# A change to a kernel

A Trainium2 kernel in Tile for eight cores. Each change is traced through the code before it is run; then its result is given, and at the end why.

## The inputs

From the reference program:

~~~python
kernel_name = 'mk_seq_preln_d1_jaxref_r8_c0f5d7'
_drawn_inputs = setup_float32
def setup_float32(seed: int=0):
    np.random.seed(seed)
    _w = jnp.asarray
    def _L0_attn_setup():
        import jax, jax.numpy as jnp
        import numpy as np
        EPS = 1e-08
        def log_g(x):
            return jnp.where(x >= 0, jnp.log(jax.nn.relu(x) + 0.5 + EPS), -jax.nn.softplus(-x) + EPS)
        key = jax.random.key(0)
        k_x, k_w = jax.random.split(key)
        B, S, D, H = (8, 512, 128, 128)
        x_t = jax.random.normal(k_x, (B, S, D), dtype=jnp.float32)
        std = np.sqrt(2.0 / (5.0 * (3 * H)))
        W = jax.random.normal(k_w, (3 * H, D), dtype=jnp.float32) * std
        return {'x_t': x_t, 'W': W}
    _L0_attn_in = _L0_attn_setup()
    def _L0_ffn_setup():
        import jax, jax.numpy as jnp
        import numpy as np
        B, S, D, E, F = (2, 256, 128, 8, 512)
        key = jax.random.key(0)
        k1, k2, k3, k4 = jax.random.split(key, 4)
        x = jax.random.normal(k1, (B, S, D), dtype=jnp.float32)
        gate_w = jax.random.normal(k2, (E, D), dtype=jnp.float32) * 0.02
        w1 = jax.random.normal(k3, (E, D, F), dtype=jnp.float32) * 0.02
        w2 = jax.random.normal(k4, (E, F, D), dtype=jnp.float32) * 0.02
        return {'x': x, 'gate_w': gate_w, 'w1': w1, 'w2': w2}
    _L0_ffn_in = _L0_ffn_setup()
    _d = {'L0_attn_x_t': _L0_attn_in['x_t'], 'L0_attn_W': _L0_attn_in['W'], 'L0_ffn_gate_w': _L0_ffn_in['gate_w'], 'L0_ffn_w1': _L0_ffn_in['w1'], 'L0_ffn_w2': _L0_ffn_in['w2']}
    _x0 = _d['L0_attn_x_t']
    _d['L0_attn_x_t'] = jax.random.normal(jax.random.fold_in(jax.random.key(0), 1), (16, 256, 128), dtype=_x0.dtype)
    del _x0
    return _d
def setup_float32(seed=0):
    import zlib
    import numpy as np
    out = dict(_drawn_inputs(seed))
    spreads = {}
    factors = {}
    for name, (base, spread) in spreads.items():
        noise = np.random.default_rng([zlib.crc32(name.encode()), seed]).standard_normal(out[name].shape)
        drawn = base * np.exp(spread * noise) if base else spread * noise
        out[name] = jnp.asarray(drawn.astype(out[name].dtype))
    for name, factor in factors.items():
        out[name] = (out[name] * factor).astype(out[name].dtype)
    return out
def setup_inputs():
    return {k: jnp.asarray(v).astype(jnp.bfloat16) for k, v in setup_float32(0).items()}
~~~

## The kernel

This version passes the check below.

~~~python
import concourse.bass as bass
from concourse import mybir
from concourse.libnrt import PhysicalAddress
from concourse.replica_groups import get_dma_mask_from_physical, logical_to_physical_core_id
AF = mybir.ActivationFunctionType
OP = mybir.AluOpType
AX = mybir.AxisListType
BF = mybir.dt.bfloat16
F16 = mybir.dt.float16
F32 = mybir.dt.float32
U32 = mybir.dt.uint32
I32 = mybir.dt.int32
ET = mybir.EngineType
B, S, D, E, F = 16, 256, 128, 8, 512
T = 4
C = 64
NS = E * C
NX = D + E + 1
LN_EPS = 1e-05
EPS = 1e-08
def mask_to_root(arm, r):
    base = arm.logical - arm.logical % 8
    node = arm.node_id_4
    return get_dma_mask_from_physical(logical_to_physical_core_id(base + r, node), logical_to_physical_core_id(base, node))
def input_shard_spec():
    return {"L0_attn_x_t": (("core_a", "core_b", "hbm"), None, None)}
def kernel(tc, ins, outs):
    nc = tc.nc
    out = outs[0]
    x_in = ins["L0_attn_x_t"]
    w_in = ins["L0_attn_W"]
    gw_in = ins["L0_ffn_gate_w"]
    w1_in = ins["L0_ffn_w1"]
    w2_in = ins["L0_ffn_w2"]
    with (
        tc.sbuf_pool(name="const", bufs=1) as cp,
        tc.sbuf_pool(name="work", bufs=4) as wp,
        tc.tile_pool(name="psa", bufs=3, space=bass.MemoryType.PSUM) as psa,
        tc.tile_pool(name="psb", bufs=2, space=bass.MemoryType.PSUM) as psb,
        tc.tile_pool(name="psr", bufs=1, space=bass.MemoryType.PSUM) as psr,
        tc.tile_pool(name="psx", bufs=2, space=bass.MemoryType.PSUM) as psx,
    ):
        x = cp.tile([128, 2, 2, D], BF, name="x")
        w = cp.tile([128, 3, D], BF, name="w")
        gw = cp.tile([E, D], BF, name="gw")
        xv = x_in[:, :, :].rearrange("b (p j) d -> b p j d", j=2)
        nc.sync.dma_start(out=x[:, 0], in_=xv[0])
        nc.scalar.dma_start(out=x[:, 1], in_=xv[1])
        nc.sync.dma_start(out=w[:], in_=w_in[:, :].rearrange("(c p) d -> p c d", p=128))
        nc.scalar.dma_start(out=gw[:], in_=gw_in[:, :])
        w1 = cp.tile([128, E, F], BF, name="w1")
        w2 = cp.tile([128, E, 4, D], BF, name="w2")
        for e in range(0, E, 4):
            nc.sync.dma_start(out=w1[:, e : e + 4], in_=w1_in[e : e + 4, :, :].rearrange("e d f -> d e f"))
            nc.sync.dma_start(out=w2[:, e : e + 4], in_=w2_in[e : e + 4, :, :].rearrange("e (p c) d -> p e c d", c=4))
        eps = cp.tile([128, 1], F32, name="eps")
        mhalf = cp.tile([128, 2], F32, name="mhalf")
        onesb = cp.tile([128, 128], BF, name="onesb")
        many = cp.tile([128, 128], BF, name="many")
        ident = cp.tile([128, 128], BF, name="ident")
        identh = cp.tile([128, 128], F16, name="identh")
        aug = cp.tile([128, 2, NX], F32, name="aug")
        tri = cp.tile([128, 128], BF, name="tri")
        iota8 = cp.tile([128, 2, E], F32, name="iota8")
        base = cp.tile([1, 2, E], BF, name="base")
        iotas = cp.tile([128, NS], F16, name="iotas")
        iotap = cp.tile([128, 4], F32, name="iotap")
        every = [cp.tile([128, 8, 2, D], BF, name=f"every{b}") for b in range(2)]
        nc.vector.memset(onesb[:], 1.0)
        nc.vector.memset(eps[:], LN_EPS)
        nc.vector.memset(many[:], 128.0)
        nc.vector.memset(mhalf[:], -0.5)
        for i in range(2):
            nc.vector.memset(aug[:, i, D + E : NX], (-1.0 if i == 0 else 1.0) / D)
        nc.gpsimd.affine_select(out=ident[:], in_=onesb[:], compare_op=OP.is_equal, fill=0.0, base=0,
                                pattern=[[-1, 128]], channel_multiplier=1)
        nc.gpsimd.affine_select(out=tri[:], in_=onesb[:], compare_op=OP.is_gt, fill=0.0, base=0,
                                pattern=[[1, 128]], channel_multiplier=-1)
        nc.gpsimd.iota(iota8[:], pattern=[[0, 2], [1, E]], base=0, channel_multiplier=0, allow_small_or_imprecise_dtypes=True)
        nc.gpsimd.iota(base[:], pattern=[[0, 2], [C, E]], base=0, channel_multiplier=0, allow_small_or_imprecise_dtypes=True)
        nc.gpsimd.iota(iotas[:], pattern=[[1, NS]], base=0, channel_multiplier=0, allow_small_or_imprecise_dtypes=True)
        nc.gpsimd.iota(iotap[:], pattern=[[2 * C, 4]], base=0, channel_multiplier=1, allow_small_or_imprecise_dtypes=True)
        for b in range(2):
            nc.gpsimd.memset(every[b][:].bitcast(F32), 0.0)
        nc.gpsimd.tensor_copy(aug[:, 0, 0:D], ident[:])
        nc.gpsimd.tensor_copy(identh[:], ident[:])
        wT = cp.tile([128, 3, 128], BF, name="wT")
        st = cp.tile([128, 4, 6], F32, name="st")
        mv = cp.tile([128, 4, 2], F32, name="mv")
        sd = cp.tile([128, 4], F32, name="sd")
        rs = cp.tile([128, 4], F32, name="rs")
        xn = cp.tile([128, 4, D], BF, name="xn")
        xnT = [cp.tile([128, S], BF, name=f"xnT{b}") for b in range(2)]
        sp = [cp.tile([128, 2, S], F32, name=f"sp{b}") for b in range(2)]
        dd = [cp.tile([128, S], F32, name=f"d{b}") for b in range(2)]
        gsum = cp.tile([E, 1], F32, name="gsum")
        gm = cp.tile([E, 1], F32, name="gm")
        gwc = cp.tile([E, D], F32, name="gwc")
        xr = cp.tile([128, 4, 128], F32, name="xr")
        fg = [cp.tile([128, S], F32, name=f"fg{b}") for b in range(2)]
        sh = [cp.tile([128, S], F32, name=f"sh{b}") for b in range(2)]
        gg = [cp.tile([128, S], F32, name=f"gg{b}") for b in range(2)]
        v = [cp.tile([128, S], F32, name=f"v{b}") for b in range(2)]
        hT = [cp.tile([128, S], F32, name=f"hT{b}") for b in range(2)]
        res = [cp.tile([128, 2, D], BF, name=f"res{b}") for b in range(2)]
        m8 = [cp.tile([128, 2, 8], F32, name=f"m8{b}") for b in range(2)]
        i8 = [cp.tile([128, 2, 8], U32, name=f"i8{b}") for b in range(2)]
        mask = [cp.tile([128, 2, E], BF, name=f"mask{b}") for b in range(2)]
        tie = [cp.tile([128, 2], BF, name=f"tie{b}") for b in range(2)]
        prod = [cp.tile([128, 2, E], F32, name=f"prod{b}") for b in range(2)]
        slot = [cp.tile([128, 2], F32, name=f"slot{b}") for b in range(2)]
        slot16 = [cp.tile([128, 2], F16, name=f"slot16{b}") for b in range(2)]
        lg = [cp.tile([128, 2, E + 1], F32, name=f"lg{b}") for b in range(2)]
        sq = cp.tile([128, D], BF, name="sq")
        ss = [cp.tile([128, 2], F32, name=f"ss{b}") for b in range(2)]
        vs = [cp.tile([128, 2], F32, name=f"vs{b}") for b in range(2)]
        rs2 = [cp.tile([128, 2], F32, name=f"rs2{b}") for b in range(2)]
        xc = [cp.tile([128, 2, D], BF, name=f"xc{b}") for b in range(2)]
        P = [cp.tile([128, 2, NS], BF, name=f"P{b}") for b in range(2)]
        xs = [[cp.tile([128, NS // n], BF, name=f"xs{b}{i}") for i in range(n)] for b, n in ((0, 2), (1, 1))]
        srow = [cp.tile([128, S], F16, name=f"srow{b}") for b in range(2)]
        PT = [[cp.tile([128, S], BF, name=f"PT{b}{q}") for q in range(4)] for b in range(2)]
        most = cp.tile([1, 1], I32, name="most")
        warm = cp.tile([128, 1], F32, name="warm")
        def stats(b):
            for j in range(2):
                nc.vector.bn_stats(st[:, 2 * b + j], x[:, b, j])
        def spread(b):
            for j in range(2):
                nc.vector.bn_aggr(mv[:, 2 * b + j], st[:, 2 * b + j])
            bs = slice(2 * b, 2 * b + 2)
            nc.scalar.activation(sd[:, bs], mv[:, bs, 1], AF.Sqrt, bias=eps[:])
        def inverse(b):
            bs = slice(2 * b, 2 * b + 2)
            nc.vector.reciprocal(rs[:, bs], sd[:, bs])
        def normed(b, j, eng, pn):
            t = 2 * b + j
            eng.tensor_scalar(xn[:, t], x[:, b, j], mv[:, t, 0:1], rs[:, t : t + 1], op0=OP.subtract, op1=OP.mult)
            nc.tensor.transpose(pn[:, j], xn[:, t], ident[:])
        def gates(b, pn):
            nc.vector.tensor_copy(xnT[b][:].rearrange("d (p j) -> d j p", j=2), pn[:])
            g = psa.tile([128, 2, S], F32, tag="pa", name="gfi")
            for c in range(2):
                nc.tensor.matmul(g[:, c], lhsT=wT[:, c], rhs=xnT[b][:], start=True, stop=True)
            nc.scalar.activation(sp[b][:], g[:], AF.Softplus, scale=-1.0)
        def drive(b, gh):
            nc.vector.scalar_tensor_tensor(gg[b][:], gh[b][:], 0.5 + EPS, sh[b][:], op0=OP.add, op1=OP.max)
        def weigh(b, eng):
            eng.scalar_tensor_tensor(v[b][:], fg[b][:], 1.0, gg[b][:], op0=OP.subtract, op1=OP.mult)
        def scan(b):
            nc.vector.tensor_tensor_scan(hT[b][:], fg[b][:], v[b][:], 0.0, op0=OP.mult, op1=OP.add)
        def add_state(b):
            for j in range(2):
                hj = hT[b][:].rearrange("d (p j) -> d j p", j=2)[:, j]
                nc.tensor.matmul(x1[b][:, j], lhsT=hj, rhs=aug[:, 1], start=False, stop=j == 1)
        def logits(b):
            nc.vector.tensor_copy(lg[b][:], x1[b][:, :, D:NX])
        def peak(b):
            for j in range(2):
                nc.vector.max(m8[b][:, j], lg[b][:, j, 0:E])
        def squares(b, j):
            nc.scalar.activation(sq[:], x1[b][:, j, 0:D], AF.Square, bias=lg[b][:, j, E : E + 1], accum_out=ss[b][:, j : j + 1])
        def rstd(b, js):
            nc.gpsimd.tensor_scalar(vs[b][:, js], ss[b][:, js], 1.0 / D, LN_EPS, op0=OP.mult, op1=OP.add)
            nc.gpsimd.tensor_tensor(rs2[b][:, js], vs[b][:, js], mhalf[:, js], op=OP.pow)
        def onehot(b):
            nc.vector.tensor_tensor(mask[b][:], lg[b][:, :, 0:E], m8[b][:, :, 0:1].to_broadcast([128, 2, E]), op=OP.is_equal)
        def ties(b):
            nc.vector.tensor_tensor(tie[b][:], m8[b][:, :, 0], m8[b][:, :, 1], op=OP.is_equal)
        t = {}
        def first(b):
            pool, tag = ((psr, "pr"), (psb, "pb"))[b]
            rk = t["rk", b] = pool.tile([128, 4, E], F32, tag=tag, name="rk")
            nc.tensor.matmul(rk[:, 0:2], lhsT=onesb[0:1, :], rhs=base[:], start=True, stop=False)
        def rank(b):
            rk = t["rk", b]
            nc.tensor.matmul(rk[:, 0:2], lhsT=tri[:], rhs=mask[b][:], start=False, stop=False)
            nc.tensor.matmul(rk[:, 1], lhsT=onesb[:], rhs=mask[b][:, 0], start=False, stop=b == 0)
            if b == 1:
                for i in range(2):
                    for j in range(2):
                        nc.tensor.matmul(rk[:, 2 + i], lhsT=onesb[:], rhs=mask[i][:, j], start=False, stop=False)
                for i in range(2):
                    nc.tensor.matmul(rk[:, 2 + i, 0:2], lhsT=many[:], rhs=tie[i][:], start=False, stop=i == 1)
        def centre(b):
            for j in range(2):
                nc.scalar.activation(xc[b][:, j], x1[b][:, j, 0:D], AF.Identity, bias=lg[b][:, j, E : E + 1])
        def pick(b):
            nc.vector.tensor_tensor(prod[b][:], mask[b][:], t["rk", b][:, 0:2], op=OP.mult)
        def place(b):
            nc.vector.tensor_reduce(slot[b][:], prod[b][:], axis=AX.X, op=OP.add)
        def place16(b):
            nc.vector.tensor_copy(slot16[b][:], slot[b][:])
        def spread_slots(b):
            psl = t["psl", b] = psr.tile([128, 2, 128], F32, tag="pr", name="psl")
            for j in range(2):
                nc.tensor.matmul(psl[:, j], lhsT=slot16[b][:, j : j + 1].to_broadcast([128, 128]), rhs=identh[:], start=True, stop=True)
        def slotrow(b):
            nc.scalar.copy(srow[b][:], t["psl", b][:].rearrange("p t q -> p (t q)"))
        def sortmat(b, j):
            nc.vector.tensor_scalar(P[b][:, j], iotas[:], slot[b][:, j : j + 1], rs2[b][:, j : j + 1], op0=OP.is_equal, op1=OP.mult)
        def gather(b, j):
            k = len(xs[b])
            n = NS // k
            for i in range(k):
                if j == 0:
                    t["xs", b, i] = psa.tile([128, n], F32, tag="pa", name="pxs")
            for i in range(k):
                nc.tensor.matmul(t["xs", b, i][:], lhsT=xc[b][:, j], rhs=P[b][:, j, i * n : (i + 1) * n], start=j == 0, stop=j == 1)
        def sorted_rows(b, i, eng):
            if eng is nc.scalar:
                eng.copy(xs[b][i][:], t["xs", b, i][:])
            else:
                eng.tensor_copy(xs[b][i][:], t["xs", b, i][:])
        def unsortmat(b, q):
            nc.vector.tensor_scalar(PT[b][q][:], srow[b][:], iotap[:, q : q + 1], None, op0=OP.is_equal)
        def up(b, q):
            h = t["h", b, q] = psa.tile([128, 2, 4, C], F32, tag="pa", name="h")
            for k in range(2):
                e = 2 * q + k
                n = E // len(xs[b])
                for c in range(4):
                    nc.tensor.matmul(h[:, k, c], lhsT=w1[:, e, c::4], rhs=xs[b][e // n][:, (e % n) * C : (e % n + 1) * C],
                                     start=True, stop=True)
        def act(b, q):
            g = t["g", b, q] = wp.tile([128, 2, 4, C], BF, name="g")
            nc.scalar.activation(g[:], t["h", b, q][:], AF.Gelu)
        def down(b, q):
            pool, tag = ((psb, "pb"), (psb, "pb"), (psr, "pr"), (psb, "pb"))[q]
            o = t["o", b, q] = pool.tile([128, D], F32, tag=tag, name="o")
            for c in range(4):
                for k in range(2):
                    nc.tensor.matmul(o[k * C : (k + 1) * C], lhsT=t["g", b, q][:, k, c], rhs=w2[:, 2 * q + k, c], start=c == 0, stop=c == 3)
        def outb(b, q):
            ob = t["ob", b, q] = wp.tile([128, D], BF, name="ob")
            nc.vector.tensor_copy(ob[:], t["o", b, q][:])
        def back(b, q):
            for j in range(2):
                nc.tensor.matmul(x1[b][:, j, 0:D], lhsT=PT[b][q][:, j * 128 : (j + 1) * 128], rhs=t["ob", b, q][:],
                                 start=False, stop=q == 3 and j == 1, skip_group_check=True)
        def result(b, eng):
            if eng is nc.scalar:
                eng.copy(res[b][:], x1[b][:, :, 0:D])
            else:
                eng.tensor_copy(res[b][:], x1[b][:, :, 0:D])
        def largest():
            nc.vector.tensor_reduce(most[:], t["rk", 1][0:1, 2:4].rearrange("p b e -> p (b e)"), axis=AX.X, op=OP.max)
        def every_expert():
            xa = cp.tile([128, 4, D], BF, name="xa")
            xaT = cp.tile([128, 4, 128], BF, name="xaT")
            mf = cp.tile([128, 4, E], F32, name="mf")
            acc = cp.tile([128, 4, D], F32, name="acc")
            for b in range(2):
                for j in range(2):
                    u = 2 * b + j
                    nc.tensor.matmul(x1[b][:, j], lhsT=xr[:, u], rhs=aug[:, 0], start=j == 0, stop=False)
                add_state(b)
                nc.vector.tensor_copy(acc[:, 2 * b : 2 * b + 2], x1[b][:, :, 0:D])
                for j in range(2):
                    nc.vector.max_index(i8[b][:, j], m8[b][:, j], lg[b][:, j, 0:E])
                nc.vector.tensor_tensor(mf[:, 2 * b : 2 * b + 2], iota8[:], i8[b][:, :, 0:1].to_broadcast([128, 2, E]), op=OP.is_equal)
                for j in range(2):
                    u = 2 * b + j
                    nc.vector.tensor_scalar(xa[:, u], xc[b][:, j], rs2[b][:, j : j + 1], None, op0=OP.mult)
                    pa = psb.tile([128, 128], BF, tag="pb", name="pa")
                    nc.tensor.transpose(pa[:], xa[:, u], ident[:])
                    nc.vector.tensor_copy(xaT[:, u], pa[:])
            for e in range(E):
                ga = wp.tile([128, 4, 4, 128], BF, name="ga")
                for c in range(4):
                    ha = psa.tile([128, 4, 128], F32, tag="pa", name="ha")
                    nc.tensor.matmul(ha[:], lhsT=w1[:, e, c::4], rhs=xaT[:], start=True, stop=True)
                    nc.scalar.activation(ga[:, c], ha[:], AF.Gelu)
                for u in range(4):
                    oa = psb.tile([128, D], F32, tag="pb", name="oa")
                    for c in range(4):
                        nc.tensor.matmul(oa[:], lhsT=ga[:, c, u], rhs=w2[:, e, c], start=c == 0, stop=c == 3)
                    nc.vector.scalar_tensor_tensor(acc[:, u], oa[:], mf[:, u, e : e + 1], acc[:, u], op0=OP.mult, op1=OP.add)
            for b in range(2):
                nc.gpsimd.tensor_copy(res[b][:], acc[:, 2 * b : 2 * b + 2])
        def busy(n, pool=psa, tag="pa"):
            pb = pool.tile([128, 512], F32, tag=tag, name="busy")
            for _ in range(n):
                nc.tensor.matmul(pb[:], lhsT=ident[:], rhs=x[:].rearrange("p b j d -> p (b j d)"), start=True, stop=True)
        with tc.manual_schedule(engines={ET.PE, ET.Activation, ET.DVE}):
            pxr = psx.tile([128, 4, 128], BF, tag="px", name="pxr")
            for b in range(2):
                for j in range(2):
                    nc.tensor.transpose(pxr[:, 2 * b + j], x[:, b, j], ident[:])
            pw = psr.tile([128, 3, 128], BF, tag="pr", name="pw")
            for c in range(3):
                nc.tensor.transpose(pw[:, c], w[:, c], ident[:])
            pn = [psb.tile([128, 2, 128], BF, tag="pb", name="pn") for b in range(2)]
            stats(0)
            spread(0)
            stats(1)
            nc.scalar.copy(xr[:], pxr[:])
            inverse(0)
            spread(1)
            nc.scalar.copy(wT[:], pw[:])
            normed(0, 0, nc.vector, pn[0])
            normed(0, 1, nc.vector, pn[0])
            inverse(1)
            normed(1, 0, nc.vector, pn[1])
            normed(1, 1, nc.vector, pn[1])
            gates(0, pn[0])
            gates(1, pn[1])
            nc.vector.tensor_reduce(gsum[:], gw[:], axis=AX.X, op=OP.add)
            nc.vector.tensor_scalar(gm[:], gsum[:], 1.0 / D, None, op0=OP.mult)
            nc.vector.tensor_scalar(gwc[:], gw[:], gm[:], None, op0=OP.subtract)
            gh = [psb.tile([128, S], F32, tag="pb", name="gh") for b in range(2)]
            for b in range(2):
                nc.tensor.matmul(gh[b][:], lhsT=wT[:, 2], rhs=xnT[b][:], start=True, stop=True)
            pg = psr.tile([128, E], F32, tag="pr", name="pg")
            nc.tensor.transpose(pg[:], gwc[:], aug[0:E, 0, 0:E])
            busy(1)
            nc.vector.tensor_copy(aug[:, 0, D : D + E], pg[:])
            nc.vector.tensor_scalar(aug[:, 1, 0 : D + E], aug[:, 0, 0 : D + E], -1.0, None, op0=OP.mult)
            for b in range(2):
                nc.vector.tensor_tensor(dd[b][:], sp[b][:, 0], sp[b][:, 1], op=OP.subtract)
            x1 = []
            for b in range(2):
                xl = psx.tile([128, 2, NX], F32, tag="px", name="x1")
                for j in range(2):
                    nc.tensor.matmul(xl[:, j], lhsT=xr[:, 2 * b + j], rhs=aug[:, 0], start=j == 0, stop=False)
                x1.append(xl)
            for b in range(2):
                nc.scalar.activation(sh[b][:], gh[b][:], AF.Sigmoid)
            for b in range(2):
                nc.scalar.activation(fg[b][:], dd[b][:], AF.Sigmoid, scale=-1.0)
            nc.scalar.activation(warm[:], eps[:], AF.Gelu)
            drive(0, gh)
            drive(1, gh)
            weigh(0, nc.vector)
            weigh(1, nc.vector)
            scan(0)
            scan(1)
            busy(2)
            add_state(0)
            add_state(1)
            plan = [
                (19.90, logits, 0), (20.12, peak, 0), (20.40, onehot, 0), (20.50, logits, 1), (20.60, ties, 0), (20.72, peak, 1),
                (21.00, onehot, 1), (21.10, pick, 0), (21.19, ties, 1), (21.30, place, 0), (21.45, sortmat, 0, 0),
                (21.77, pick, 1), (21.86, place16, 0), (21.91, place, 1), (21.95, sortmat, 0, 1), (22.30, place16, 1), (22.38, largest),
                (22.90, sortmat, 1, 0), (23.23, sortmat, 1, 1),
                (23.70, unsortmat, 0, 0), (23.90, unsortmat, 0, 1), (24.10, unsortmat, 0, 2), (24.30, unsortmat, 0, 3),
                (24.90, sorted_rows, 1, 0, nc.vector), (25.52, unsortmat, 1, 0), (25.72, unsortmat, 1, 1), (25.92, unsortmat, 1, 2),
                (26.12, unsortmat, 1, 3), (26.50, outb, 0, 0), (26.76, outb, 0, 1), (27.02, outb, 0, 2), (27.28, outb, 0, 3),
                (28.20, result, 0, nc.vector), (28.60, outb, 1, 0), (28.86, outb, 1, 1), (29.12, outb, 1, 2), (29.38, outb, 1, 3),
                (20.13, squares, 0, 0), (20.47, squares, 0, 1), (20.82, squares, 1, 0), (21.16, squares, 1, 1), (21.50, centre, 0), (22.00, centre, 1),
                (20.53, rstd, 0, slice(0, 1)), (21.30, rstd, 0, slice(1, 2)), (22.00, rstd, 1, slice(0, 2)),
                (22.83, sorted_rows, 0, 0, nc.scalar), (23.10, sorted_rows, 0, 1, nc.scalar), (23.36, slotrow, 0),
                (23.70, act, 0, 0), (24.18, act, 0, 1), (24.66, act, 0, 2), (25.14, slotrow, 1), (25.40, act, 0, 3), (25.88, act, 1, 0),
                (26.36, act, 1, 1), (26.84, act, 1, 2), (27.32, act, 1, 3), (30.00, result, 1, nc.scalar),
                (20.35, first, 0), (20.36, first, 1), (20.69, rank, 0), (20.90, busy, 1), (21.29, rank, 1), (21.55, busy, 1),
                (22.00, gather, 0, 0), (22.27, busy, 1), (22.50, gather, 0, 1), (22.80, spread_slots, 0), (22.95, busy, 1),
                (23.30, up, 0, 0), (23.56, up, 0, 1), (23.83, up, 0, 2), (24.10, gather, 1, 0), (24.37, gather, 1, 1), (24.65, spread_slots, 1),
                (24.80, up, 0, 3), (25.70, up, 1, 0), (25.95, up, 1, 1), (26.00, down, 0, 0), (26.37, down, 0, 1), (26.63, down, 0, 2), (26.90, down, 0, 3),
                (26.05, up, 1, 2), (27.15, up, 1, 3), (27.45, back, 0, 0), (27.55, back, 0, 1), (27.65, back, 0, 2), (27.75, back, 0, 3),
                (28.10, down, 1, 0), (28.47, down, 1, 1), (28.73, down, 1, 2), (29.00, down, 1, 3),
                (29.30, back, 1, 0), (29.40, back, 1, 1), (29.50, back, 1, 2), (29.60, back, 1, 3),
            ]
            for _, stage, *args in sorted(plan, key=lambda p: p[0]):
                stage(*args)
            n = nc.values_load(most[0:1, 0:1], engines=[ET.PE, ET.Activation, ET.DVE, ET.Pool], min_val=0, max_val=S + S * 128)
        with tc.If(n > C, preferred_fallthrough_block=False):
            every_expert()
        with tc.collective(replica_groups=[list(range(8))], shared_outs=[every[0][:], every[1][:]], sems=2) as cc:
            sems = cc.sems
            for arm in tc.SwitchCoreId([ET.Pool], n=256):
                me = arm.logical % 8
                if me == 0:
                    total = 0
                    for r in range(1, 8):
                        total += bin(mask_to_root(arm, r)).count("1")
                    cc.wait_entry_barrier(synchronizes=[every[0][:], every[1][:]])
                    for b in range(2):
                        cc.wait_inc(sems[b], total, acquire=[every[b][:]])
                else:
                    root = PhysicalAddress.from_phys(logical_to_physical_core_id(arm.logical - me, arm.node_id_4), node_id=arm.node_id_4)
                    for b in range(2):
                        cc.remote_dma(every[b][:, me], res[b][:], remote_sem=sems[b], pid=root.pnc, routing_id=root.rid,
                                      dma_engine_mask=mask_to_root(arm, me))
        ov = out[:, :, :].rearrange("(r b) (p j) d -> b p r j d", r=8, j=2)
        for b in range(2):
            eng = nc.sync if b == 0 else nc.scalar
            eng.dma_start(out=ov[b][:, 0], in_=res[b][:])
            eng.dma_start(out=ov[b][:, 1:4], in_=every[b][:, 1:4])
            eng.dma_start(out=ov[b][:, 4:8], in_=every[b][:, 4:8])
~~~

## The check

Each version is built for the chip and then run in the instruction-level simulator with its race detector on. The run must end, and the outputs must be finite and agree with the reference within bounds. A version can fail by a data race, a semaphore race, a deadlock, NaN or inf, wrong values, a read of memory that it has not written, or a refusal by the build. The simulator fills memory that was never written with NaN and refuses most reads of bytes that still belong to an earlier tile. Tile gives a tile its slot at its first write; tiles of one tag take their slots in the order in which the code first writes them, while other ready work may be reordered; a deadlock over slots is found when the kernel is built.

## Change 1, to the kernel above

~~~diff
--- before.py
+++ after.py
@@ -34,7 +34,7 @@
     w2_in = ins["L0_ffn_w2"]
     with (
         tc.sbuf_pool(name="const", bufs=1) as cp,
-        tc.sbuf_pool(name="work", bufs=4) as wp,
+        tc.sbuf_pool(name="work", bufs=8) as wp,
         tc.tile_pool(name="psa", bufs=3, space=bass.MemoryType.PSUM) as psa,
         tc.tile_pool(name="psb", bufs=2, space=bass.MemoryType.PSUM) as psb,
         tc.tile_pool(name="psr", bufs=1, space=bass.MemoryType.PSUM) as psr,
@@ -117,7 +117,7 @@
         rs2 = [cp.tile([128, 2], F32, name=f"rs2{b}") for b in range(2)]
         xc = [cp.tile([128, 2, D], BF, name=f"xc{b}") for b in range(2)]
         P = [cp.tile([128, 2, NS], BF, name=f"P{b}") for b in range(2)]
-        xs = [[cp.tile([128, NS // n], BF, name=f"xs{b}{i}") for i in range(n)] for b, n in ((0, 2), (1, 1))]
+        xs = [[cp.tile([128, NS // n], BF, name=f"xs{b}{i}") for i in range(n)] for b, n in ((0, 2), (1, 2))]
         srow = [cp.tile([128, S], F16, name=f"srow{b}") for b in range(2)]
         PT = [[cp.tile([128, S], BF, name=f"PT{b}{q}") for q in range(4)] for b in range(2)]
         most = cp.tile([1, 1], I32, name="most")
@@ -200,18 +200,23 @@
         def sortmat(b, j):
             nc.vector.tensor_scalar(P[b][:, j], iotas[:], slot[b][:, j : j + 1], rs2[b][:, j : j + 1], op0=OP.is_equal, op1=OP.mult)
         def gather(b, j):
-            k = len(xs[b])
-            n = NS // k
-            for i in range(k):
-                if j == 0:
-                    t["xs", b, i] = psa.tile([128, n], F32, tag="pa", name="pxs")
-            for i in range(k):
-                nc.tensor.matmul(t["xs", b, i][:], lhsT=xc[b][:, j], rhs=P[b][:, j, i * n : (i + 1) * n], start=j == 0, stop=j == 1)
+            if j == 0:
+                if b == 0:
+                    t["xs", b] = [psa.tile([128, NS // 2], F32, tag="pa", name="pxs")[:] for _ in range(2)]
+                else:
+                    pxs = psb.tile([128, NS], F32, tag="pb", name="pxs")
+                    t["xs", b] = [pxs[:, i * 256 : (i + 1) * 256] for i in range(2)]
+                    t["xs", b, "all"] = pxs
+            if b == 0:
+                for i in range(2):
+                    nc.tensor.matmul(t["xs", b][i], lhsT=xc[b][:, j], rhs=P[b][:, j, i * 256 : (i + 1) * 256], start=j == 0, stop=j == 1)
+            else:
+                nc.tensor.matmul(t["xs", b, "all"][:], lhsT=xc[b][:, j], rhs=P[b][:, j], start=j == 0, stop=j == 1)
         def sorted_rows(b, i, eng):
             if eng is nc.scalar:
-                eng.copy(xs[b][i][:], t["xs", b, i][:])
+                eng.copy(xs[b][i][:], t["xs", b][i])
             else:
-                eng.tensor_copy(xs[b][i][:], t["xs", b, i][:])
+                eng.tensor_copy(xs[b][i][:], t["xs", b][i])
         def unsortmat(b, q):
             nc.vector.tensor_scalar(PT[b][q][:], srow[b][:], iotap[:, q : q + 1], None, op0=OP.is_equal)
         def up(b, q):
@@ -343,20 +348,20 @@
                 (21.00, onehot, 1), (21.10, pick, 0), (21.19, ties, 1), (21.30, place, 0), (21.45, sortmat, 0, 0),
                 (21.77, pick, 1), (21.86, place16, 0), (21.91, place, 1), (21.95, sortmat, 0, 1), (22.30, place16, 1), (22.38, largest),
                 (22.90, sortmat, 1, 0), (23.23, sortmat, 1, 1),
-                (23.70, unsortmat, 0, 0), (23.90, unsortmat, 0, 1), (24.10, unsortmat, 0, 2), (24.30, unsortmat, 0, 3),
-                (24.90, sorted_rows, 1, 0, nc.vector), (25.52, unsortmat, 1, 0), (25.72, unsortmat, 1, 1), (25.92, unsortmat, 1, 2),
-                (26.12, unsortmat, 1, 3), (26.50, outb, 0, 0), (26.76, outb, 0, 1), (27.02, outb, 0, 2), (27.28, outb, 0, 3),
+                (24.50, unsortmat, 0, 0), (24.60, unsortmat, 0, 1), (24.70, unsortmat, 0, 2), (24.80, unsortmat, 0, 3),
+                (24.40, sorted_rows, 1, 0, nc.vector), (24.41, sorted_rows, 1, 1, nc.vector), (25.52, unsortmat, 1, 0), (25.72, unsortmat, 1, 1), (25.92, unsortmat, 1, 2),
+                (26.12, unsortmat, 1, 3), (26.25, outb, 0, 0), (26.35, outb, 0, 1), (26.45, outb, 0, 2), (26.50, outb, 0, 3),
                 (28.20, result, 0, nc.vector), (28.60, outb, 1, 0), (28.86, outb, 1, 1), (29.12, outb, 1, 2), (29.38, outb, 1, 3),
                 (20.13, squares, 0, 0), (20.47, squares, 0, 1), (20.82, squares, 1, 0), (21.16, squares, 1, 1), (21.50, centre, 0), (22.00, centre, 1),
                 (20.53, rstd, 0, slice(0, 1)), (21.30, rstd, 0, slice(1, 2)), (22.00, rstd, 1, slice(0, 2)),
                 (22.83, sorted_rows, 0, 0, nc.scalar), (23.10, sorted_rows, 0, 1, nc.scalar), (23.36, slotrow, 0),
-                (23.70, act, 0, 0), (24.18, act, 0, 1), (24.66, act, 0, 2), (25.14, slotrow, 1), (25.40, act, 0, 3), (25.88, act, 1, 0),
-                (26.36, act, 1, 1), (26.84, act, 1, 2), (27.32, act, 1, 3), (30.00, result, 1, nc.scalar),
+                (23.70, act, 0, 0), (24.18, act, 0, 1), (24.66, act, 0, 2), (25.20, slotrow, 1), (24.95, act, 0, 3), (25.30, act, 1, 0),
+                (25.50, act, 1, 1), (25.90, act, 1, 2), (26.40, act, 1, 3), (30.00, result, 1, nc.scalar),
                 (20.35, first, 0), (20.36, first, 1), (20.69, rank, 0), (20.90, busy, 1), (21.29, rank, 1), (21.55, busy, 1),
                 (22.00, gather, 0, 0), (22.27, busy, 1), (22.50, gather, 0, 1), (22.80, spread_slots, 0), (22.95, busy, 1),
-                (23.30, up, 0, 0), (23.56, up, 0, 1), (23.83, up, 0, 2), (24.10, gather, 1, 0), (24.37, gather, 1, 1), (24.65, spread_slots, 1),
-                (24.80, up, 0, 3), (25.70, up, 1, 0), (25.95, up, 1, 1), (26.00, down, 0, 0), (26.37, down, 0, 1), (26.63, down, 0, 2), (26.90, down, 0, 3),
-                (26.05, up, 1, 2), (27.15, up, 1, 3), (27.45, back, 0, 0), (27.55, back, 0, 1), (27.65, back, 0, 2), (27.75, back, 0, 3),
+                (23.30, up, 0, 0), (23.56, up, 0, 1), (23.83, up, 0, 2), (23.60, gather, 1, 0), (23.90, gather, 1, 1), (24.30, spread_slots, 1),
+                (24.50, up, 0, 3), (24.90, up, 1, 0), (25.20, up, 1, 1), (26.10, down, 0, 0), (26.20, down, 0, 1), (26.30, down, 0, 2), (26.40, down, 0, 3),
+                (25.60, up, 1, 2), (26.00, up, 1, 3), (27.45, back, 0, 0), (27.55, back, 0, 1), (27.65, back, 0, 2), (27.75, back, 0, 3),
                 (28.10, down, 1, 0), (28.47, down, 1, 1), (28.73, down, 1, 2), (29.00, down, 1, 3),
                 (29.30, back, 1, 0), (29.40, back, 1, 1), (29.50, back, 1, 2), (29.60, back, 1, 3),
             ]
~~~

### Trace

1. The hunks in order.
 - `work` pool `bufs` goes from 4 to 8. Tags touched: `g` and `ob` in the main plan, `ga` in `every_expert`.
 - `xs[1]` becomes two [128, 256] tiles instead of one [128, 512] tile.
 - `gather`: batch 0 keeps two `pa` tiles, now stored as views. Batch 1 takes one [128, 512] F32 tile from `psb` tag `pb`, with two 256-column views. `sorted_rows` reads `t["xs", b][i]`.
 - `plan`: new times for `unsortmat` 0, `sorted_rows` 1 (now two), `outb` 0, `slotrow` 1, several `act`, `gather` 1, `spread_slots` 1, `up` and `down` 0.

2. Space for `bufs=8`. One `g` is 2·4·64·2 = 1 KiB, one `ob` 256 B, one `ga` 4·4·128·2 = 4 KiB, so the pool goes from about 21 to 42 KiB. The constants: `w1` and `w2` 16 KiB, `every` 8, the five pairs `fg` to `hT` 10, `sp` 4, `P` 4, `PT` 4, and the rest under 30 KiB. The sum stays near 120 KiB, against about 208 KiB usable by the Trainium skill's SBUF page. No space fault.

3. PSUM size. `NS` is 512, so the new `pxs` is 512·4 = 2048 bytes, exactly one bank, and the `pb` slot was already one bank. The pools hold 3+2+1+2 = 8 banks, unchanged. The matmul `lhsT=xc[b][:, j], rhs=P[b][:, j]` has 128 stationary columns and 512 moving columns, within the limit.

4. Accumulation flags in `gather` 1. With j=0, `start` clears and overwrites the whole bank; with j=1, `stop` adds to all 512 columns. Only this group uses the bank while `pxs` lives. Could the two 256-column views carry clashing flags? For batch 1 no matmul goes through the views; they are only read. For batch 0 each half is its own tile and bank, so its two `start` matmuls clear separate banks.

5. Indices of `xs[1]`. `up` computes `n = E // len(xs[b])` = 4. Trip q=0: e=0,1 use `xs[1][0]` columns 0:64 and 64:128. q=1: e=2,3 end at column 256. q=2: e=4 uses `xs[1][1]` columns 0:64. q=3: e=7 uses columns 192:256. View i covers `i * 256 : (i + 1) * 256`, so slot e·64+c lands as before. Both tiles are written, at 24.40 and 24.41, before `up, 1, 0` at 24.90. No unwritten read, no shift.

6. Names and program order in the sorted plan. `gather, 1, 0` (23.60) sets `t["xs", 1]`, after `sortmat` 1 (22.90, 23.23) and `centre, 1` (22.00). `gather, 1, 1` (23.90) precedes both copies. `spread_slots, 1` (24.30) precedes `slotrow, 1` (25.20), which precedes `unsortmat` 1 (25.52). `slotrow, 0` (23.36) precedes `unsortmat` 0 (24.50). The pairs `up`/`act`: 24.50/24.95, 24.90/25.30, 25.20/25.50, 25.60/25.90, 26.00/26.40. The pairs `down`/`outb` of batch 0: 26.10/26.25, 26.20/26.35, 26.30/26.45, 26.40/26.50. `back` starts at 27.45. Every producer is traced before its consumer, so no key is missing and no dependency is reversed.

7. Tag `pa`, three slots, under the fixed engine orders. After `busy` at 22.95, `up` 00, 01 and 02 (23.30, 23.56, 23.83) need the two `pxs` released by the scalar copies at 22.83 and 23.10, and the `busy` tile, which has no reader. `up, 0, 3` (24.50) needs `act, 0, 0` (23.70). `up, 1, 0` needs `act, 0, 1` (24.18). `up, 1, 1` (25.20) needs `act, 0, 2` (24.66). `up, 1, 2` (25.60) needs `act, 0, 3` (24.95). `up, 1, 3` (26.00) needs `act, 1, 0` (25.30). Each releaser sits earlier in the merged order.

8. Tag `g`. Is there a cycle through `act, 1, 0`, which stands before any `down`? With four buffers the fifth `g` would wait for `down, 0, 0` at 26.10, behind `up, 1, 3` on PE, which waits for `act, 1, 0`: a cycle. With eight buffers all of `g` 00 to 13 have their own slots, so no `act` waits for a `down`. The first hunk closes that one. Tag `ob` likewise has eight tiles for eight slots.

9. Tag `pb`, two slots. First writes on PE, after `pn` 0 and `pn` 1: `gh` 0, `gh` 1, `rk` 1 (20.36), `pxs` (23.60), `o` 00 (26.10), `o` 01 (26.20), `o` 03 (26.40), then `o` 10, 11, 13. `rk` 1 takes the slot of `gh` 0, `pxs` that of `gh` 1; both were freed by the sigmoids and `drive`. `o` 00 follows `rk` 1, last read by `largest` at 22.38. `o` 01 follows `pxs`, last read at 24.41. `o` 03 waits for `outb, 0, 0` (26.25), which needs only `down, 0, 0` and, before it on DVE, `unsortmat` 1. Those need `slotrow, 1`, whose predecessor `act, 0, 3` needs `up, 0, 3` on PE: all earlier. `o` 10 needs `outb, 0, 1`, `o` 11 `outb, 0, 3`, `o` 13 `outb, 1, 0` (28.60 before 29.00). No cycle.

10. Tag `pr`, one slot, after `pw` and `pg`: `rk` 0, `psl` 0 (22.80, after `pick, 0` at 21.10), `psl` 1 (24.30, after `slotrow, 0` at 23.36), `o` 02 (26.30, after `slotrow, 1` at 25.20), `o` 12 (28.73, after `outb, 0, 2`). Clean.

11. Bank collisions and overlap. `sorted_rows` 1 reads the `pxs` bank on DVE while PE writes `psl` in `pr` and `h` in `pa`: other banks. The PSUM page makes a collision a matter of one bank and quadrant, and Tile orders same-bank accesses within a tensor and by slot release. The two DVE copies each have one PSUM input and write bf16 to SBUF, which is legal.

12. Batch 0 stores `psa.tile(...)[:]` and drops the tile object. Could the slot be freed early? Releases are built from all accessors of a tile, and the copies at 22.83 and 23.10 access it through the view. No printed line frees it sooner.

13. `every_expert` runs after the plan and reads `xc`, `rs2`, `m8` and `lg`, none of them altered. Its `pa` and `pb` tiles follow readers that have all been issued. The collective and the output DMAs are untouched.

14. Weighing: no fault was found. The riskiest new access is `pxs` in `pb`, between `rk` 1 and the `o` tiles; the copies at 24.40 and 24.41 before `down, 0, 1` at 26.20 close it. The early `act` 1 stages are closed by `bufs=8`. The forecast is a pass, with the dropped tile objects of step 12 as the small remaining doubt.

Verdict before the run: it passes the check (chance of passing: 89 in 100).

### Result

The version passed the check.

## Why change 1 passed

A near version deadlocked:

~~~text
concourse.bass_interp.DeadlockException: Deadlock detected!
Tile g_454 (needed by I-455, InstActivation from kernel.py::232) is waiting for a slot of tag 'g' (without tag= or offset=, a tile's tag is its name) of pool 'work' (bufs=4); all of that tag's slots are held by g_399, g_411, g_429, g_442.
Tile h_472 (needed by I-473, InstMatmult from kernel.py::228) is waiting for a slot of tag 'pa' of pool 'psa' (bufs=3); all of that tag's slots are held by h_433, h_445, h_459.
If the tiles on a line above must be live at the same time, raise bufs= for their tag or give some of them another tag.
[cut]
~~~

From that version to this one:

~~~diff
--- before.py
+++ after.py
@@ -35,5 +35,5 @@
     with (
         tc.sbuf_pool(name="const", bufs=1) as cp,
-        tc.sbuf_pool(name="work", bufs=4) as wp,
+        tc.sbuf_pool(name="work", bufs=8) as wp,
         tc.tile_pool(name="psa", bufs=3, space=bass.MemoryType.PSUM) as psa,
         tc.tile_pool(name="psb", bufs=2, space=bass.MemoryType.PSUM) as psb,
@@ -351,5 +351,5 @@
                 (24.50, unsortmat, 0, 0), (24.60, unsortmat, 0, 1), (24.70, unsortmat, 0, 2), (24.80, unsortmat, 0, 3),
                 (24.40, sorted_rows, 1, 0, nc.vector), (24.41, sorted_rows, 1, 1, nc.vector), (25.52, unsortmat, 1, 0), (25.72, unsortmat, 1, 1), (25.92, unsortmat, 1, 2),
-                (26.12, unsortmat, 1, 3), (26.50, outb, 0, 0), (26.76, outb, 0, 1), (27.02, outb, 0, 2), (27.28, outb, 0, 3),
+                (26.12, unsortmat, 1, 3), (26.25, outb, 0, 0), (26.35, outb, 0, 1), (26.45, outb, 0, 2), (26.50, outb, 0, 3),
                 (28.20, result, 0, nc.vector), (28.60, outb, 1, 0), (28.86, outb, 1, 1), (29.12, outb, 1, 2), (29.38, outb, 1, 3),
                 (20.13, squares, 0, 0), (20.47, squares, 0, 1), (20.82, squares, 1, 0), (21.16, squares, 1, 1), (21.50, centre, 0), (22.00, centre, 1),
~~~

The easiest place to break was tag `g`. The change moves `act, 1, 0` to 25.30 and `up, 1, 3` to 26.00, both ahead of `down, 0, 0` at 26.10, the first reader of a batch 0 `g`. By then four `g` tiles of batch 0 are live and `act, 1, 0` needs a fifth. `tc.sbuf_pool(name="work", bufs=8)` supplies it: the main plan writes eight `g`, so none waits for a `down`.

The near version has `bufs=4`. It also has the `outb` stages of batch 0 later in the plan, which leaves the order of the stages on DVE as it is, and the message names neither `ob` nor `pb`. Its message says that `g_454` waits while `g_399, g_411, g_429, g_442` hold all slots, and that `h_472` waits while `h_433, h_445, h_459` hold `pa`. The numbers rise in plan order, eight matmuls to an `up`, so these are the tiles of `act, 1, 0`, the four `g` of batch 0, `up, 1, 3`, and `up` 10, 11 and 12. The circle: `act, 1, 0` waits for `down, 0, 0`; that stands behind `up, 1, 3` on PE; that waits for the slot which `act, 1, 0` frees.

The deciding rule fits the message and the code: a slot is freed only after its tile's last use, and inside `tc.manual_schedule` the order on each engine listed in `engines=` is fixed. In the kernel before the change `bufs=4` was enough because `down, 0, 0` at 26.00 stood before `up, 1, 2` at 26.05 and `up, 1, 3` at 27.15. The near version failed while building, so nothing reaches a chip.

The trace in hindsight. The forecast was right. Step 8 decided it: it named the circle with four buffers, "behind `up, 1, 3` on PE, which waits for `act, 1, 0`", and closed it with eight; the near version's message shows that circle. No step that the forecast rests on is found false. Step 4 is loose where it says that `stop` adds: the second matmul adds because its `start` is false. Recounted: `g` 1 KiB, `ob` 256 B and `ga` 4 KiB give 21 KiB at four buffers and 42 at eight; `pxs` is 2048 bytes; the pools make 8 banks; `o` 03 needs `outb, 0, 0`. Step 12 rested on Tile's release rule rather than on a kernel line; the pass settles its early-release doubt for this schedule, and shows that the slot waits of steps 7, 9 and 10 close no circle. Chip behaviour: not run.

To carry over. When a manual schedule moves a later batch's producers ahead of an earlier batch's consumers, count the live tiles of each tag at that point, and follow each slot wait through the fixed engine orders to see whether `bufs=` still breaks the circle.
